# A change to a kernel

A Trainium2 kernel in raw Bass. Each change is traced through the code before it is run; then its result is given, and at the end why.

## The inputs

From the reference program:

~~~python
kernel_name = 'mk_cond_resid_d2_seqx_r2_c74ad0'
~~~

The reference program's inputs, by name, type and shape:

~~~text
x: float32 [16, 512, 512]
itok_B_0_8: int32 [16]
itok_B_0_7: int32 [16]
L0_cond_W1: float32 [10, 512, 128]
L0_cond_b1: float32 [10, 128]
L0_cond_W2: float32 [10, 128, 512]
L0_cond_b2: float32 [10, 512]
L0_cond_gamma: float32 [10, 512]
L0_cond_beta: float32 [10, 512]
L1_cond_W1: float32 [512, 2048]
L1_cond_b1: float32 [2048]
L1_cond_W2: float32 [2048, 384]
L1_cond_b2: float32 [384]
L1_cond_We: float32 [8, 2048, 128]
L1_cond_be: float32 [8, 128]
~~~

## The kernel

This version passes the check below. Parts that the changes do not touch are left out, as marked.

~~~python
import numpy as np
import concourse.bass as bass
from concourse import mybir
P = 128
class Pair:
    def __init__(self, index):
        self.index = index
    def batch(self, b):
        return self.index * 2 + b
    def count(self, per_pair, extra):
        return self.index * per_pair + extra
    def front(self, per_pair, extra):
        return (self.index - 1) * per_pair + extra
def build(nc, xT, x, lang, expert, a_w1, a_b1, a_w2, a_b2, a_gamma, a_beta,
# ... lines 15 to 18 left out
    BATCHES, TOK, D = x.shape
    HID = m_b1.shape[0] * m_b1.shape[1]
    SHARED, PART = m_w2.shape[1], m_we.shape[-1]
    LANGS, EXPERTS = a_w1.shape[0], m_we.shape[0]
    PAIRS = BATCHES // 2
    KC = D // P
    TT = TOK // P
    HC = HID // P
    GROUPS = HC // 2
    WIDE = PART + SHARED + PART
# ... lines 29 to 56 left out
    aw = sb("aw", [P, 2, 2, D], f32r)
    aw_raw = sb("aw_raw", [P, 2, 2, D], f32, "aw")
# ... lines 59 to 63 left out
    x1 = sb("x1", [P, 2, TT, D])
    resid = sb("resid", [P, 2, TT, D])
    xs = sb("xs", [P, TT, D])
    vecs = sb("vecs", [P, 3, D])
    m_bias = sb("m_bias", [P, 2, D])
# ... lines 69 to 86 left out
    w2_kept = nc.dram_tensor("w2_kept", [GROUPS, P, 2, 2, SHARED], f32r, kind="Internal").ap()
    x1_turned = nc.dram_tensor("x1_turned", [PAIRS, 2, TT, KC, P, P], f32, kind="Internal").ap()
    up_a, up_b, up_c = (nc.alloc_psum_tensor(f"up_{n}", [P, TOK], f32) for n in "abc")
    down = [nc.alloc_psum_tensor(f"down{t}", [P, D], f32) for t in range(TT)]
# ... lines 91 to 101 left out
    in_b1, in_vec, in_gamma, in_mb = (sems(n, 2) for n in ("in_b1_", "in_vec", "in_gamma", "in_mb"))
# ... lines 103 to 118 left out
    dve_xlo, dve_h0lo, b_low, dve_t = (sem(n) for n in ("dve_xlo", "dve_h0lo", "b_low", "dve_t"))
    pool_var = sem("pool_var")
    dve_u, dve_st, dve_mv, dve_var, dve_gm, dve_x1 = (
        sem(n) for n in ("dve_u", "dve_st", "dve_mv", "dve_var", "dve_gm", "dve_x1"))
    dve_out = sems("dve_out", 2)
    dve_w1, dve_w2 = sem("dve_w1"), sem("dve_w2")
    pool_c, pool_ident, aw_rounded, aw_split = sem("pool_c"), sem("pool_ident"), sem("aw_rounded"), sem("aw_split")
    pool_xb, pool_rstd, pool_res = sem("pool_xb"), sem("pool_rstd"), sem("pool_res")
# ... lines 127 to 135 left out
    pairs = [Pair(n) for n in range(PAIRS)]
    first, last_pair = pairs[0], pairs[-1]
# ... lines 138 to 145 left out
    def b21_raw(c):
        return resid[:, 0, c, :]
# ... lines 148 to 159 left out
    def vec_tile(m, b, n):
        return resid[:, 1, n, :] if m is first and b == 1 else vecs[:, n, :]
    B2, GAMMA, BETA = range(3)
    def before(i):
        return pairs[i.index - 1]
# ... lines 165 to 169 left out
    def group_done(eng, pr, b, k):
        if k % 2 == 0:
            eng.wait_ge(pe_h[b], pr.count(GROUPS // 2, k // 2 + 1))
        else:
            eng.wait_ge(pe_y[b], pr.count(2 * GROUPS, TT * (k // 2 + 1)))
    def slots_free(eng, i, b, k):
        if k >= 2:
            group_done(eng, i, b, k - 2)
        elif i is not first:
# ... lines 179 to 182 left out
    FIRST_BANKS = down, (up_b, up_c, aux, down[0])
    FIRST_B11, FIRST_B21 = (down[3], down[1]), (down[2], down[1])
    FIRST_B12, FIRST_B22 = (down[3], up_b), (aux, down[0])
    FIRST_C = up_a, down[2], down[1], up_c
    WARMING = 12, 2, 0, 0
    def three_passes(eng, bank, a_hi, a_lo, b_hi, b_lo, opens, closes):
        eng.matmul(bank, a_hi, b_hi, start=opens, stop=False, skip_group_check=True)
        eng.matmul(bank, a_hi, b_lo, start=False, stop=False, skip_group_check=True)
        return eng.matmul(bank, a_lo, b_hi, start=False, stop=closes, skip_group_check=True)
# ... lines 192 to 247 left out
    def pe_p1(eng, i, m, k):
        if i is pairs[1] and k == 0:
            eng.wait_ge(pool_w1, 3)
        elif i is not first:
# ... lines 252 to 261 left out
    def pe_p5(eng, i, m, k):
# ... lines 263 to 265 left out
        if i is pairs[1] and k == 0:
# ... lines 267 to 296 left out
    def tile_columns(pr, b, k, h, part, t):
        return g[:, b, k % 2, h, part, t * P:(t + 1) * P]
    def pe_down(eng, pr, b, k, halves=range(2)):
        opens, closes = k % 2 == 0, k % 2 == 1
        if pr is first:
            eng.wait_ge(dve_w2, k + 1)
        else:
            eng.wait_ge(dve_w2, GROUPS)
            eng.wait_ge(in_w2[k % 2], pr.count(8 * GROUPS, 16 * (k // 2 + 1)))
        eng.wait_ge(pool_e[b], pr.count(GROUPS, k + 1))
        cols = slice(b * PART, b * PART + D)
        for h in halves:
            eng.wait_ge(dve_glo[b], pr.count(2 * GROUPS, 2 * k + h + 1))
            for t in range(TT):
                if opens and h == 0:
                    if b == 1:
                        eng.wait_ge(dve_out[0], pr.count(4 * GROUPS, 2 * TT * (k // 2) + 2 * (t + 1)))
                    elif pr is first and k == 0:
                        eng.wait_ge(act_gelu, 4)
                        eng.wait_ge(act_b12, 2)
                        eng.wait_ge(dve_t, 6)
                    else:
                        eng.wait_ge(dve_out[1], pr.count(2 * GROUPS, TT * (k // 2 - 1) + t + 1))
                last = three_passes(eng, down[t][:, :], tile_columns(pr, b, k, h, HI, t), tile_columns(pr, b, k, h, LO, t),
# ... lines 321 to 326 left out
    def pe_adapter_up(eng, m, b, k, bank=aux):
        if k == 0:
            eng.wait_ge(aw_split, m.front(4, 2 * b + 1))
            if b == 0 and m is pairs[1]:
                eng.wait_ge(dve_t, 5)
# ... lines 332 to 357 left out
    def pe_first_x_part(eng, b, t, k):
# ... lines 359 to 367 left out
        if b == 1 and k == 0 and t == 3:
            eng.wait_ge(dve_x1, 1)
# ... lines 370 to 390 left out
    def pe_transpose(eng, m, b, c, bank=aux):
        for t in range(TT):
            last = eng.transpose(bank[:, t * P:(t + 1) * P], x1[:, b, t, c * P:(c + 1) * P], ident[:, :])
        last.then_inc(pe_tr[b], 1)
    def pe_first_transpose(eng, of, c, bank):
        for t in range(TT):
            col = (of == B21) * 2 * P + c * P
            last = eng.matmul(bank[:, t * P:(t + 1) * P], x1[:, 0, t, col:col + P], ident[:, :], is_transpose=True,
# ... lines 399 to 407 left out
    def pe_first_b12(eng, t):
        eng.wait_ge(dve_x1, TT + t + 1)
        for c in range(2):
            last = eng.matmul(FIRST_B12[c][:, t * P:(t + 1) * P], x1[:, 1, t, c * P:(c + 1) * P], ident[:, :],
# ... lines 412 to 435 left out
    def pe_step(eng, i, m, k):
# ... lines 437 to 443 left out
        if k % 2 == 0:
            if k >= 2:
                pe_down(eng, i, 0, k - 1)
            elif i is not first:
                pe_down(eng, before(i), 0, GROUPS - 1)
        else:
            if k >= 2:
                pe_down(eng, i, 1, k - 2)
            elif i is not first:
# ... lines 453 to 467 left out
        if k % 2 == 0:
            if k >= 2:
                pe_down(eng, i, 1, k - 2)
            elif i is not first:
                pe_down(eng, before(i), 1, GROUPS - 2)
        elif i is last_pair and k == GROUPS - 1:
# ... lines 474 to 491 left out
    def act_g(eng, i, k, tile):
# ... lines 493 to 495 left out
        elif tile == C11:
            eng.wait_ge(pe_p[2], seven(i, k + 1))
        elif tile == C12:
            eng.wait_ge(dve_c12, seven(i, k + 1))
        elif tile == C22:
# ... lines 501 to 507 left out
        eng.activation(values, source, ACT.Gelu, bias=m_b1_sb[:, j:j + 1]).then_inc(act_gelu, 1)
# ... lines 509 to 519 left out
    def act_relu(eng, m, b, bank=aux):
# ... lines 521 to 523 left out
        if m is not first:
            eng.wait_ge(pe_a2, m.count(2 * TT, b * TT))
            if b == 0:
                eng.wait_ge(dve_t, m.count(8, 0))
# ... lines 528 to 558 left out
    def act_first_b12_copy(eng, c, bank):
        eng.wait_ge(pe_tr[1], c + 1)
        eng.wait_ge(dve_t, c + 1)
# ... lines 562 to 573 left out
    def act_t_hi(eng, m, of, c):
        eng.wait_ge(dve_t, m.count(8, T_ORDER.index((of, c)) + 1))
# ... lines 576 to 583 left out
    def act_w2_hi(eng, k):
        eng.wait_ge(in_w2[k % 2], 16 * (k // 2 + 1))
        eng.copy(w2[:, k % 2, :, HI, PART:D], w2_raw[:, k % 2, :, LO, PART:D]).then_inc(act_w2hi, 1)
# ... lines 587 to 615 left out
    def act_step(eng, i, m, k):
# ... lines 617 to 620 left out
            return
        if k > 0:
            act_g(eng, i, k - 1, C21)
        elif i is not first:
            act_g(eng, before(i), GROUPS - 1, C21)
        if i is not first and k < GROUPS - 1 and (k > 0 or before(i) is not first):
            load_w1(eng, i, k + 1)
        act_seed_b(eng, i, k)
        if k > 0:
            act_keep_p5(eng, i, k)
        if k == 1:
            act_keep_u2(eng, i, k)
        if i is first and k % 2 == 1:
            act_w2_hi(eng, k - 1)
        if k == 0 and before(i) is first:
            act_next_blocks(eng, i)
        if k == 0 and i is not first:
            if before(i) is not first:
                for c in range(2):
                    act_t_hi(eng, i, T3, c)
            for c in range(2):
                act_block_hi(eng, i, B22, c)
            if before(i) is first:
                load_w1(eng, i, k + 1)
                for c in range(2):
                    act_t_hi(eng, i, T3, c)
            act_keep_p5(eng, i, k)
            if m:
                act_aw_hi(eng, m, 0, 0)
            act_keep_u2(eng, i, k)
            for c in range(2):
                act_t_hi(eng, i, T4, c)
        if m:
            if k in (2, 4):
                act_relu(eng, m, k // 2 - 1)
            if k in (1, 2, 3):
                b, c = ADAPTER_UP[k]
                act_xT_hi(eng, m, b, c)
                act_xT_hi(eng, m, b, c + 1)
            if k > 0 and k in ADAPTER_WEIGHTS:
                act_aw_hi(eng, m, *ADAPTER_WEIGHTS[k])
            if k == GROUPS - 1:
                for c in range(2):
                    act_block_hi(eng, m, B11, c)
                if i is not first:
                    load_w1(eng, m, 0)
        if k > 1:
            act_keep_u2(eng, i, k)
        if i is first and k == GROUPS - 1:
            act_w1_hi(eng, k + 1)
        act_g(eng, i, k, C11)
        if i is first and k < GROUPS - 1:
            act_w1_hi(eng, k + 1)
        if m and k == GROUPS - 1:
            for c in range(2):
                act_t_hi(eng, m, T1, c)
        if m and k == 0:
            act_xT_hi(eng, m, 0, 0)
            act_xT_hi(eng, m, 0, 1)
        act_g(eng, i, k, C12)
        if i is first and k == GROUPS - 1:
            act_w2_hi(eng, k)
        act_g(eng, i, k, C22)
        if i is first and k in (3, 5):
            act_w2_hi(eng, k)
        if m and k == GROUPS - 1 and i is not first:
            act_next_blocks(eng, m)
    def dve_sum_c12(eng, i, k):
        eng.wait_ge(pe_p[3], seven(i, k + 1))
        eng.wait_ge(act_u2, seven(i, k + 1))
        eng.tensor_tensor(u2[:, :], up_c[:, :], u2[:, :], ALU.add).then_inc(dve_c12, 1)
    def dve_sum_c22(eng, i, k):
        eng.wait_ge(pe_p[7], seven(i, k + 1))
        eng.wait_ge(act_p5, seven(i, k + 1))
        eng.tensor_tensor(q[:, :], up_b[:, :], q[:, :], ALU.add).then_inc(dve_c22, 1)
    def dve_g_lo(eng, i, k, tile):
        b, h = ((0, 0), (1, 0), (1, 1), (0, 1))[tile]
        eng.wait_ge(act_ghi[b], i.count(2 * GROUPS, 2 * k + h + 1))
        eng.tensor_tensor(g[:, b, k % 2, h, LO, :], g_raw[:, b, k % 2, h, LO, :],
                          raw(g[:, b, k % 2, h, HI, :]), ALU.subtract).then_inc(dve_glo[b], 1)
# ... lines 701 to 723 stand in the diff
        eng.wait_ge(act_xhi, m.front(2 * KC, b * KC + k + 1))
        eng.tensor_tensor(tile[:, LO, :], values[:, LO, :], raw(tile[:, HI, :]), ALU.subtract).then_inc(dve_xlo, 1)
    def dve_h0_lo(eng, m, b):
        tile, values = h0_tile(m, b)
        eng.wait_ge(act_h0hi, m.front(2, b + 1))
        eng.tensor_tensor(tile[:, LO, :], values[:, LO, :], raw(tile[:, HI, :]), ALU.subtract).then_inc(dve_h0lo, 1)
    def dve_add_adapter(eng, m, b, t, bank):
        n = b * TT + t + 1
        eng.wait_ge(pe_a2, m.count(2 * TT, n))
        eng.wait_ge(pool_xb, m.front(4 * TT, 2 * n))
        eng.tensor_tensor(x1[:, b, t, :], bank[:, :], x1[:, b, t, :], ALU.add).then_inc(dve_u, 1)
    def dve_moments(eng, m, b, t):
        n = b * TT + t + 1
        eng.wait_ge(dve_u, m.front(2 * TT, n))
        eng.bn_stats(stats[:, :], x1[:, b, t, :]).then_inc(dve_st, 1)
        eng.wait_ge(dve_st, m.count(2 * TT, n))
        eng.memset(spare[:, :], 0.0)
        eng.bn_aggr(mean_var[:, b, t, :], stats[:, :]).then_inc(dve_mv, 1)
        eng.wait_ge(dve_mv, m.count(2 * TT, n))
        eng.tensor_scalar(var_eps[:, n - 1:n], mean_var[:, b, t, 1:2], EPS, None, ALU.add).then_inc(dve_var, 1)
        if t == 0:
            eng.wait_ge(in_gamma[b], m.count(16, 16))
        eng.scalar_tensor_tensor(out=x1[:, b, t, :], in0=x1[:, b, t, :], scalar=mean_var[:, b, t, 0:1],
                                 in1=vec_tile(m, b, GAMMA), op0=ALU.subtract, op1=ALU.mult).then_inc(dve_gm, 1)
    def dve_b2_lo(eng):
        low = slice(LOW_ROW, B2_ROWS)
        eng.wait_ge(pool_b2hi, 1)
        eng.tensor_tensor(b2_row[low, HI, :], b2_row_raw[low, LO, :], raw(b2_row[low, HI, :]),
                          ALU.subtract).then_inc(dve_b2lo, 1)
    def dve_first_x_beta(eng, t):
        eng.wait_ge(pe_x, t + 1)
        if t == 0:
            eng.wait_ge(in_vec[0], 16)
        eng.tensor_tensor(x1[:, 0, t, :], FIRST_BANKS[0][t][:, :], vec_tile(first, 0, BETA),
                          ALU.add).then_inc(dve_first_beta, 1)
    def dve_first_moments(eng, b, t, bank):
        n = b * TT + t + 1
        eng.wait_ge(pe_a2, n)
        eng.bn_stats(stats[:, :], bank[:, :]).then_inc(dve_st, 1)
        eng.wait_ge(dve_st, n)
        eng.memset(spare[:, :], 0.0)
        eng.bn_aggr(mean_var[:, b, t, :], stats[:, :]).then_inc(dve_mv, 1)
        eng.wait_ge(dve_mv, n)
        if t == 0:
            eng.wait_ge(in_gamma[b], 16)
        eng.scalar_tensor_tensor(out=bank[:, :], in0=bank[:, :], scalar=mean_var[:, b, t, 0:1],
                                 in1=vec_tile(first, b, GAMMA), op0=ALU.subtract, op1=ALU.mult).then_inc(dve_gm, 1)
    def dve_first_finish(eng, b, t, bank):
        n = b * TT + t + 1
        if b == 0:
            eng.wait_ge(dve_first_beta, t + 1)
        else:
            eng.wait_ge(pool_first_beta, t + 1)
        eng.wait_ge(pool_rstd, n)
        eng.wait_ge(dve_gm, n)
        eng.scalar_tensor_tensor(out=x1[:, b, t, :], in0=bank[:, :], scalar=rstd[:, n - 1:n],
                                 in1=x1[:, b, t, :], op0=ALU.mult, op1=ALU.add).then_inc(dve_x1, 1)
    def dve_finish(eng, m, b, t):
        n = b * TT + t + 1
        eng.wait_ge(pool_rstd, m.count(2 * TT, n))
        eng.wait_ge(dve_gm, m.count(2 * TT, n))
        eng.scalar_tensor_tensor(out=x1[:, b, t, :], in0=x1[:, b, t, :], scalar=rstd[:, n - 1:n],
                                 in1=xs[:, t, :], op0=ALU.mult, op1=ALU.add).then_inc(dve_x1, 1)
    def dve_finishes(eng, m, k):
        if m and k - 1 in ADAPTER_DOWN:
            b, t = ADAPTER_DOWN[k - 1]
            dve_finish(eng, m, b, t)
            dve_finish(eng, m, b, t + 1)
    def dve_turn(eng, m, b, t):
        n = b * TT + t + 1
        eng.wait_ge(dve_x1, m.count(2 * TT, n))
        if b == 0 and t == 0:
            eng.wait_ge(pe_a1, m.count(2 * KC, 2 * KC))
        if b == 1 and t % 2 == 0:
            eng.wait_ge(kept_turned[0][t // 2], m.front(16 * Q, 16 * Q))
        eng.transpose(turned[:, t, :, :], x1[:, b, t, :].rearrange("p (j r) -> p j r", r=B32)).then_inc(dve_turned, 1)
    def dve_turns(eng, m, b, t):
        dve_turn(eng, m, b, t)
        dve_turn(eng, m, b, t + 1)
    def dve_b_lo(eng, m, of, c, bank=None):
# ... lines 804 to 807 left out
    def dve_t1(eng, m, c):
        block_landed(eng, m, B12, c)
        eng.wait_ge(b_low, b_count(m, B11, c))
        eng.tensor_tensor(t1[:, c, :], b12[:, c, :], t1[:, c, :], ALU.subtract).then_inc(dve_t, 1)
# ... lines 812 to 815 left out
    def dve_first_t1(eng, c):
        eng.wait_ge(act_kept, c + 1)
        eng.wait_ge(act_first_b12, c + 1)
        eng.tensor_tensor(t1[:, c, :], FIRST_B12[c][:, :], t1[:, c, :], ALU.subtract).then_inc(dve_t, 1)
    def dve_first_t4(eng, c):
        eng.wait_ge(pe_first, 4)
        eng.wait_ge(act_kept, 2 + c + 1)
        eng.wait_ge(dve_t, T_ORDER.index((T2, c)) + 1)
        eng.tensor_tensor(bo_raw[:, T4, c, LO, :], b21_raw(c), t2_raw(c), ALU.subtract).then_inc(dve_t, 1)
# ... lines 825 to 828 left out
    def dve_t3(eng, m, c, bank=None):
# ... lines 830 to 836 left out
        eng.tensor_tensor(bo_raw[:, T3, c, LO, :], source, b12[:, c, :], ALU.subtract).then_inc(dve_t, 1)
    def dve_t2(eng, m, c, bank=None):
# ... lines 839 to 843 left out
        eng.wait_ge(dve_t, m.count(8, c + 1))
        source = block_raw(B22, c) if bank is None else bank[:, :]
        eng.tensor_tensor(t2_raw(c), source, t1[:, c, :], ALU.subtract).then_inc(dve_t, 1)
    def dve_t4(eng, m, c):
        block_landed(eng, m, B21, c)
        eng.wait_ge(pe_p[4], seven(m, 0))
        eng.wait_ge(dve_t, m.count(8, T_ORDER.index((T2, c)) + 1))
        eng.tensor_tensor(bo_raw[:, T4, c, LO, :], block_raw(B21, c), t2_raw(c), ALU.subtract).then_inc(dve_t, 1)
    def dve_weight_sums(eng, k):
        w, n = w1_raw[:, k % 2, LO], 0
        eng.wait_ge(in_w1raw[k % 2], 48 * (k // 2 + 1))
        eng.tensor_tensor(w[:, S1, :], a21[:, k % 2, :], w[:, A22, :], ALU.add).then_inc(dve_s, 1)
# ... lines 856 to 864 left out
    def dve_w2_lo(eng, k):
        eng.wait_ge(act_w2hi, k + 1)
        eng.tensor_tensor(w2[:, k % 2, :, LO, PART:D], w2_raw[:, k % 2, :, LO, PART:D],
                          raw(w2[:, k % 2, :, HI, PART:D]), ALU.subtract).then_inc(dve_w2, 1)
# ... lines 869 to 997 left out
    def dve_step(eng, i, m, k):
        if i is first:
            if k == 1:
                dve_second_step(eng, i, m)
            elif k > 1:
# ... lines 1003 to 1006 left out
            dve_g_lo(eng, i, k - 1, C21)
        else:
            dve_g_lo(eng, before(i), GROUPS - 1, C21)
        if k == 0:
            dve_next_blocks(eng, i)
        if m and last:
            for c in range(2):
                dve_b_lo(eng, m, B11, c)
        if m:
            if k in (2, 4):
                dve_h0_lo(eng, m, k // 2 - 1)
            if k in (2, 3):
                b, c = ADAPTER_UP[k]
                dve_xT_lo(eng, m, b, c)
                dve_xT_lo(eng, m, b, c + 1)
        if k == 1 or k > 2:
            dve_g_lo(eng, i, k - 1, C12)
            dve_g_lo(eng, i, k - 1, C22)
        if k % 2 == 0:
            if k >= 2:
                dve_down_sum(eng, i, 0, k - 1)
        else:
            if k >= 2:
                dve_down_sum(eng, i, 1, k - 2)
            else:
                dve_down_sum(eng, before(i), 1, GROUPS - 1)
        if k == 2:
            dve_g_lo(eng, i, k - 1, C12)
            dve_g_lo(eng, i, k - 1, C22)
        if m and k == 5:
            dve_turns(eng, m, 0, 2)
            dve_finish(eng, m, *ADAPTER_DOWN[k - 1])
            dve_sum_c12(eng, i, k)
            b, t = ADAPTER_DOWN[k - 1]
            dve_finish(eng, m, b, t + 1)
        elif m and k == 4:
            dve_sum_c12(eng, i, k)
            dve_finishes(eng, m, k)
        else:
            dve_finishes(eng, m, k)
        if m and k in (5, 6):
            dve_turns(eng, m, 1, 2 * (k - 5))
        if m and k == 1:
            dve_xT_lo(eng, m, 0, 2)
            dve_xT_lo(eng, m, 0, 3)
        if m and last:
            for c in range(2):
                dve_t1(eng, m, c)
        if not (m and k in (4, 5)):
            dve_sum_c12(eng, i, k)
        dve_sum_c22(eng, i, k)
        dve_g_lo(eng, i, k, C11)
        if m and k == 0:
            dve_xT_lo(eng, m, 0, 0)
            dve_xT_lo(eng, m, 0, 1)
        if k == 0:
            dve_g_lo(eng, before(i), GROUPS - 1, C12)
            dve_g_lo(eng, before(i), GROUPS - 1, C22)
        if m and k in ADAPTER_DOWN:
            b, t = ADAPTER_DOWN[k]
            dve_add_adapter(eng, m, b, t, up_a)
            dve_add_adapter(eng, m, b, t + 1, up_c)
            dve_moments(eng, m, b, t)
            dve_moments(eng, m, b, t + 1)
        if m and k == 4:
            dve_turns(eng, m, 0, 0)
        if m and last:
            for c in range(2):
                dve_t2(eng, m, c)
            for c in range(2):
                dve_b_lo(eng, m, B21, c)
        if not m and last:
            dve_g_lo(eng, i, k, C12)
            dve_g_lo(eng, i, k, C22)
    def pool_aw_lo(eng, m, b, n):
        tile, values = aw_tile(m, b, n)
        eng.wait_ge(aw_rounded, m.front(4, 2 * b + n + 1))
        eng.tensor_tensor(tile[:, LO, :], values[:, LO, :], raw(tile[:, HI, :]), ALU.subtract).then_inc(aw_split, 1)
    def pool_biases(eng, m, b, t):
        n = 2 * (b * TT + t)
# ... lines 1087 to 1099 stand in the diff
    def pool_b2_hi(eng):
        eng.wait_ge(in_b2[0], 32)
        eng.tensor_tensor(b2_row[:, HI, :], b2_row_raw[:, LO, :], ones[0:B2_ROWS, 0, :].to_broadcast([B2_ROWS, TOK]),
                          ALU.mult).then_inc(pool_b2hi, 1)
    def pool_first_x_beta(eng, t):
        eng.wait_ge(in_first_x[t], 16)
        if t == 0:
            eng.wait_ge(in_vec[1], 16)
        eng.tensor_tensor(x1[:, 1, t, :], x1[:, 1, t, :], vec_tile(first, 1, BETA), ALU.add).then_inc(pool_first_beta, 1)
    def pool_first_w1_lo(eng, n):
        if n < 2:
            s = slice(n * A22, n * A22 + 2)
            eng.wait_ge(act_first_w, n + 1)
        else:
            s = slice(A11, A22) if n == 2 else slice(A22, S3 + 1)
            eng.wait_ge(act_w1hi, GROUPS)
        eng.tensor_tensor(w1[:, 0, LO, s, :], w1_raw[:, 0, LO, s, :], raw(w1[:, 0, HI, s, :]),
                          ALU.subtract).then_inc(pool_w1, 1)
    def pool_rsqrt(eng, m, b, t):
        n = b * TT + t + 1
        if m is first:
            eng.wait_ge(dve_mv, n)
            eng.tensor_scalar(var_eps[:, n - 1:n], mean_var[:, b, t, 1:2], EPS, None, ALU.add).then_inc(pool_var, 1)
            eng.wait_ge(pool_var, n)
        else:
            eng.wait_ge(dve_var, m.front(2 * TT, n))
        eng.tensor_tensor(rstd[:, n - 1:n], var_eps[:, n - 1:n], minus_half[:, :], ALU.pow).then_inc(pool_rstd, 1)
# ... lines 1127 to 1140 stand in the diff
        cols = slice(0, PART) if b == 0 else slice(D, WIDE)
        return w2[:, k % 2, :, HI, cols], w2[:, k % 2, :, LO, cols], w2_raw[:, k % 2, :, LO, cols]
    def pool_expert(eng, i, b, k):
        hi, lo, values = expert_tiles(b, k)
        eng.wait_ge(in_e[b][k % 2], i.count(8 * GROUPS, 16 * (k // 2 + 1)))
        if expert_hi_made_by_act(i, b, k):
            eng.wait_ge(act_eh[b], k + b)
        else:
            by_act = 0 if i is first and k == 0 else b + 1
            eng.tensor_copy(hi, values).then_inc(pool_eh[b], 1)
            eng.wait_ge(pool_eh[b], i.count(GROUPS, k + 1) - by_act)
        eng.tensor_tensor(lo, values, raw(hi), ALU.subtract).then_inc(pool_e[b], 1)
    def pool_t_lo(eng, m, of, c):
        eng.wait_ge(act_thi, m.count(8, T_ORDER.index((of, c)) + 1))
        eng.tensor_tensor(bo[:, of, c, LO, :], t_values(of, c), raw(bo[:, of, c, HI, :]),
                          ALU.subtract).then_inc(t_low[of], 1)
    def pool_weight_sums(eng, k):
        w, n = w1_raw[:, k % 2, LO], 4 * max(0, k - 2)
        eng.wait_ge(in_w1raw[k % 2], 48 * (k // 2 + 1))
        eng.tensor_tensor(w[:, S1, :], a21[:, k % 2, :], w[:, A22, :], ALU.add).then_inc(pool_s, 1)
        eng.tensor_tensor(w[:, S3, :], w[:, A11, :], a21[:, k % 2, :], ALU.subtract).then_inc(pool_s, 1)
        eng.wait_ge(pool_s, n + 1)
        eng.tensor_tensor(w[:, S2, :], w[:, S1, :], w[:, A11, :], ALU.subtract).then_inc(pool_s, 1)
        eng.wait_ge(pool_s, n + 3)
        eng.tensor_tensor(w[:, S4, :], w[:, A12, :], w[:, S2, :], ALU.subtract).then_inc(pool_s, 1)
    def pool_roots(eng, m, k):
        if k - 1 in ADAPTER_DOWN:
            b, t = ADAPTER_DOWN[k - 1]
            pool_rsqrt(eng, m, b, t)
            pool_rsqrt(eng, m, b, t + 1)
    def pool_first_step(eng, i, m, k):
        if k == 0:
            for c in range(2):
                pool_t_lo(eng, i, T1, c)
            return
        if k == 1:
# ... lines 1177 to 1191 stand in the diff
            pool_expert(eng, i, 0, 2)
# ... lines 1193 to 1199 stand in the diff
        if k % 2 == 1:
            pool_expert(eng, i, 0, k - 1)
            pool_expert(eng, i, 1, k - 1)
        else:
            pool_expert(eng, i, 1, k - 1)
        if k == 5:
            pool_biases(eng, m, 1, 2)
            pool_biases(eng, m, 1, 3)
        if k == 4:
            eng.wait_ge(aw_split, m.front(4, 3))
            pool_aw_lo(eng, m, 1, 1)
# ... lines 1211 to 1217 stand in the diff
            pool_expert(eng, i, 0, k)
            pool_expert(eng, i, 1, k)
        elif k % 2 == 1:
            pool_expert(eng, i, 0, k)
    def pool_step(eng, i, m, k):
        if i is first:
            pool_first_step(eng, i, m, k)
            return
        if k == 0:
            if before(i) is not first:
                pool_t_lo(eng, i, T3, 0)
                pool_t_lo(eng, i, T3, 1)
            pool_t_lo(eng, i, T4, 0)
            pool_t_lo(eng, i, T4, 1)
            if m:
                pool_aw_lo(eng, m, 0, 0)
        if m:
            pool_roots(eng, m, k)
        if k % 2 == 1:
            pool_expert(eng, i, 0, k - 1)
            pool_expert(eng, i, 1, k - 1)
        elif k > 0:
            pool_expert(eng, i, 1, k - 1)
        if m and k == 2:
            pool_aw_lo(eng, m, 1, 0)
        if k in (1, 2):
            for t in range(TT):
                pool_residual(eng, i, k - 1, t)
        if m:
            if k == 1:
                pool_aw_lo(eng, m, 0, 1)
                pool_expert(eng, i, 0, 1)
            if k in (1, 2):
                pool_biases(eng, m, 0, 2 * (k - 1))
                pool_biases(eng, m, 0, 2 * (k - 1) + 1)
            if k == 4:
                pool_aw_lo(eng, m, 1, 1)
            if k in (4, 5):
                pool_biases(eng, m, 1, 2 * (k - 4))
                pool_biases(eng, m, 1, 2 * (k - 4) + 1)
            if k == GROUPS - 1:
                for of, c in T_ORDER[:2]:
                    pool_t_lo(eng, m, of, c)
        if k % 2 == 1 and not (m and k == 1):
            pool_expert(eng, i, 0, k)
        if k == GROUPS - 1:
            pool_expert(eng, i, 1, k)
            if m:
                for of, c in T_ORDER[2:4]:
                    pool_t_lo(eng, m, of, c)
    def load_xT(eng, m, b, k):
        if m is not first:
            eng.wait_ge(pe_a1, m.count(2 * KC, b * KC + k // 2 * 2))
            if b == 0 and k < 2 and m is not pairs[1]:
                eng.wait_ge(b_low, m.count(6, 0))
                eng.wait_ge(dve_t, m.count(8, 0))
        eng.dma_start(xT_tile(m, b, k)[1][:, LO, :], xT[m.batch(b), k, :, :]).then_inc(in_xT[b][k], 16)
    def load_aw(eng, m, b, n, language):
        if m is not first:
            if n == 0:
                eng.wait_ge(pe_a1, m.count(2 * KC, b * KC))
            else:
                eng.wait_ge(pe_a2, m.count(2 * TT, b * TT))
        src = a_w1 if n == 0 else a_w2
        eng.dma_start(aw_tile(m, b, n)[1][:, LO, :], src[language, :, :]).then_inc(in_aw[b][n], 16)
    def load_first_aw(eng, language):
        halves = slice(0, D // 2), slice(D // 2, D)
        for s, landed in zip(halves, (in_aw[0][0], in_first_aw)):
            eng.dma_start(aw_tile(first, 0, 0)[1][:, LO, s], a_w1[language, :, s]).then_inc(landed, 16)
    def load_b1(eng, m, b, language):
        if m is not first:
            eng.wait_ge(act_h0, m.count(2, b - 1))
        eng.dma_start(a_b1_sb[:, b:b + 1], a_b1[language, :, :]).then_inc(in_b1[b], 16)
    def load_biases(eng, m, b, language):
        if m is pairs[1] and b == 0:
            eng.wait_ge(dve_first_beta, TT)
        elif m is not first:
            eng.wait_ge(pool_xb, m.front(4 * TT, 2 * b * TT))
        for n, src in ((B2, a_b2), (BETA, a_beta)):
            eng.dma_start(vec_tile(m, b, n), src[language, :, :].to_broadcast([P, D])).then_inc(in_vec[b], 16)
# ... lines 1298 to 1304 left out
    def load_first_x(eng):
        for t in range(TT):
            eng.dma_start(x1[:, 1, t, :], x[1, t * P:(t + 1) * P, :]).then_inc(in_first_x[t], 16)
    def load_first_beta(eng, b, language):
        eng.dma_start(vec_tile(first, b, BETA), a_beta[language, :, :].to_broadcast([P, D])).then_inc(in_vec[b], 16)
    def load_gamma(eng, m, b, language):
        if m is not first:
            eng.wait_ge(dve_gm, m.count(2 * TT, b * TT))
        eng.dma_start(vec_tile(m, b, GAMMA), a_gamma[language, :, :].to_broadcast([P, D])).then_inc(in_gamma[b], 16)
    def load_x(eng, m, b, ts=range(TT)):
        for t in ts:
            if m is not first:
                eng.wait_ge(dve_x1, m.count(2 * TT, (b - 1) * TT + t + 1))
            eng.dma_start(xs[:, t, :], x[m.batch(b), t * P:(t + 1) * P, :]).then_inc(in_x[b][t], 16)
    def load_expert_bias(eng, m, b, expert_id):
        eng.wait_ge(pool_res, m.count(2 * TT, 0))
        eng.dma_start(m_bias[:, b, SHARED:D], m_be[expert_id, :, :].to_broadcast([P, PART])).then_inc(in_mb[b], 16)
# ... lines 1322 to 1345 left out
    def load_w2_raw(eng, k):
# ... lines 1347 to 1350 left out
        eng.dma_start(w2_raw[:, k % 2, :, LO, PART:D], m_w2_groups[k, :, :, :]).then_inc(in_w2[k % 2], 16)
    def keep_w2(eng, k):
        eng.wait_ge(dve_w2, k + 1)
        eng.dma_start(raw(w2_kept[k, :, :, :, :]), raw(w2[:, k % 2, :, :, PART:D])).then_inc(kept_w2[k % 2], 16)
    def load_w2(eng, i, k):
# ... lines 1356 to 1358 left out
        eng.dma_start(raw(w2[:, k % 2, :, :, PART:D]), raw(w2_kept[k, :, :, :, :])).then_inc(in_w2[k % 2], 16)
    def load_experts(eng, k, experts):
        for b in range(2):
            cols = slice(0, PART) if b == 0 else slice(D, WIDE)
# ... lines 1363 to 1366 left out
        eng.wait_ge(dve_turned, m.front(2 * TT, b * TT + 2 * half + 2))
        blocks = x1_turned[m.index, b, ts].rearrange("t c (j i) (q e) -> q i (t c j) e", j=Q, q=Q)
        for q in range(Q):
            source = turned[q * B32:(q + 1) * B32, ts].rearrange("p t j e -> p (t j) e")
            eng.dma_start(blocks[q], source).then_inc(kept_turned[b][half], 16)
    def wait_kept(eng, m, b):
        for half in range(2):
            eng.wait_ge(kept_turned[b][half], m.front(16 * Q, 16 * Q))
    def load_blocks(eng, m, of):
        b, k = TURNED[of]
        wait_kept(eng, m, b)
        if of == B12:
            eng.wait_ge(dve_t, m.count(8, 0))
        elif of == B11:
            eng.wait_ge(dve_t, m.count(8, 0))
            eng.wait_ge(t_low[T1], m.count(2, 0))
        else:
            wait_kept(eng, m, 1 - b)
        for c in range(2):
            block = block_raw(of, c).rearrange("p (t n) -> p t n", t=TT)
            source = x1_turned[m.index, b, :, k + c].rearrange("t p n -> p t n")
            eng.dma_start(block, source).then_inc(in_turned[b][k + c], 16)
    def store(eng, i, b):
        for t in range(TT):
            if b == 0:
                eng.wait_ge(dve_out[0], i.count(4 * GROUPS, 3 * GROUPS + 2 * (t + 1)))
            else:
                eng.wait_ge(dve_out[1], i.count(2 * GROUPS, 3 * GROUPS // 2 + t + 1))
            eng.dma_start(out[i.batch(b), t * P:(t + 1) * P, :], resid[:, b, t, :]).then_inc(out_done[b][t], 16)
    def language_of(eng, m, b):
        return eng.value_load(lang[0:1, m.batch(b):m.batch(b) + 1], min_val=0, max_val=LANGS - 1)
    def expert_ids(eng, i):
        return [eng.value_load(expert[0:1, i.batch(b):i.batch(b) + 1], min_val=0, max_val=EXPERTS - 1) for b in range(2)]
    def sp_early(eng, m, language):
        load_xT(eng, m, 0, 0)
        load_xT(eng, m, 0, 1)
        load_aw(eng, m, 0, 0, language)
    def sp_pair(eng, i, m, after, ids):
        experts, language_a = ids
        for k in range(GROUPS):
            if i is first:
                if k == 0:
                    eng.wait_ge(pe_a1, 2 * KC)
                    eng.wait_ge(pe_a2, 2 * TT)
                    sp_early(eng, m, language_a)
                else:
                    if k == 4:
                        load_aw(eng, m, 1, 1, language_b)
                    load_w1_raw(eng, k + 1)
                    if k == 5:
                        first_w2(eng, k, experts)
                        keep_turned(eng, m, 0, 0)
                        keep_turned(eng, m, 0, 1)
                    if k == 1:
                        load_xT_pair(eng, m, 0, 2)
                    if k < GROUPS - 1:
                        keep_w1(eng, k)
                if k == 1 or k % 2 == 0 and k > 0:
                    keep_w2(eng, k - 1)
            elif m:
                if k == 1:
                    load_xT_pair(eng, m, 0, 2)
                if k == 5:
                    keep_turned(eng, m, 0, 0)
                    keep_turned(eng, m, 0, 1)
            if m and k == 6:
                load_blocks(eng, m, B11)
                keep_turned(eng, m, 1, 0)
            if i is first and k == 3:
                first_w2(eng, k, experts)
            if m:
                if k == 0:
                    load_aw(eng, m, 0, 1, language_a)
                    load_b1(eng, m, 0, language_a)
                    load_biases(eng, m, 0, language_a)
                    load_x(eng, m, 0)
                    load_gamma(eng, m, 0, language_a)
                    if i is first:
                        language_b = language_of(eng, m, 1)
                if k == 3:
# ... lines 1447 to 1453 stand in the diff
                    if i is not first:
                        load_aw(eng, m, 1, 1, language_b)
                    load_gamma(eng, m, 1, language_b)
                    load_x(eng, m, 1, (2, 3))
            if i is not first and k == 0:
                load_xT_pair(eng, m, 0, 0)
                store(eng, before(i), 0)
                if m:
                    language_b = language_of(eng, m, 1)
            if m and k == 2:
                load_xT_pair(eng, m, 1, 2)
            if m and i is not first and k == 6:
                keep_turned(eng, m, 1, 1)
                load_blocks(eng, m, B12)
            if k % 2 == 0 and (i is not first or k > 0):
                if i is first:
                    load_w2_raw(eng, k)
                else:
                    load_w2(eng, i, k)
                load_experts(eng, k, experts)
            if i is first and k == 6:
                keep_turned(eng, m, 1, 1)
            if m and k == GROUPS - 1:
                if i is first:
                    load_blocks(eng, m, B12)
                    load_w2_raw(eng, k)
                    load_experts(eng, k, experts)
                load_blocks(eng, m, B22)
                load_blocks(eng, m, B21)
            if i is first:
                if k == GROUPS - 1:
                    keep_w2(eng, k - 1)
                    keep_w1(eng, k)
            elif k % 2 == 1:
                load_w2(eng, i, k)
                load_experts(eng, k, experts)
            if i is not first and k == 1:
                store(eng, before(i), 1)
            if m and k == 1:
                load_xT_pair(eng, m, 1, 0)
                load_aw(eng, m, 1, 0, language_b)
            if m and k == 2:
                next_experts = expert_ids(eng, m)
                next_language = language_of(eng, after, 0) if after else None
            if after and k == GROUPS - 1:
                load_aw(eng, after, 0, 0, next_language)
        if i is first:
            keep_w2(eng, GROUPS - 1)
            keep_w1(eng, GROUPS)
        return (next_experts, next_language) if m else None
    def first_w2(eng, k, experts):
        keep_w2(eng, k - 1)
        load_w2_raw(eng, k)
        load_experts(eng, k, experts)
    def load_xT_pair(eng, m, b, k):
        if m:
            load_xT(eng, m, b, k)
            load_xT(eng, m, b, k + 1)
    def run(eng, step):
        for n, i in enumerate(pairs):
            for k in range(GROUPS):
                step(eng, i, pairs[n + 1] if n + 1 < PAIRS else None, k)
    with nc.Block() as block:
        @block.sync
        def _(eng):
            language = language_of(eng, first, 0)
            load_first_aw(eng, language)
            load_first_beta(eng, 0, language)
            load_first_b2(eng, language)
            load_b1(eng, first, 0, language)
            load_aw(eng, first, 0, 1, language)
            load_gamma(eng, first, 0, language)
            for k in range(KC):
                load_xT(eng, first, 1, k)
            load_w1_raw(eng, 0)
            eng.dma_start(m_b1_sb[:, :], m_b1).then_inc(in_const, 16)
            load_w1_raw(eng, 1)
            load_first_x(eng)
            load_w2_raw(eng, 0)
            experts = expert_ids(eng, first)
# ... lines 1534 to 1536 left out
            for b in range(2):
                eng.dma_start(m_bias[:, b, 0:SHARED], m_b2.to_broadcast([P, SHARED])).then_inc(in_mb[b], 16)
                load_expert_bias(eng, first, b, experts[b])
            ids = experts, language_of(eng, pairs[1], 0)
            for n, i in enumerate(pairs):
                ids = sp_pair(eng, i, pairs[n + 1] if n + 1 < PAIRS else None,
                              pairs[n + 2] if n + 2 < PAIRS else None, ids)
# ... lines 1544 to 1549 left out
        def _(eng):
# ... lines 1551 to 1566 left out
            eng.wait_ge(dve_x1, TT)
# ... lines 1568 to 1608 left out
        def _(eng):
# ... lines 1610 to 1654 left out
            act_xT_hi(eng, pairs[1], 0, 0)
            act_seed_b(eng, first, 1)
            act_aw_hi(eng, pairs[1], 0, 0)
            act_xT_hi(eng, pairs[1], 0, 1)
# ... lines 1659 to 1663 left out
        def _(eng):
# ... lines 1665 to 1690 left out
            dve_xT_lo(eng, pairs[1], 0, 0)
            dve_aw_lo(eng, pairs[1], 0, 0)
            dve_xT_lo(eng, pairs[1], 0, 1)
# ... lines 1694 to 1727 left out
def kernel(x, itok_B_0_8, itok_B_0_7, L0_cond_W1, L0_cond_b1, L0_cond_W2, L0_cond_b2,
# ... lines 1729 to 1732 left out
    B, S, D = x.shape
    L, _, A = L0_cond_W1.shape
    HID = L1_cond_W1.shape[1]
    E, _, PART = L1_cond_We.shape
    KC, HC = D // P, HID // P
    c = np.ascontiguousarray
    arrays = {
# ... lines 1740 to 1746 left out
        "a_b2": c(np.asarray(L0_cond_b2).reshape(L, 1, D)),
        "a_gamma": c(np.asarray(L0_cond_gamma).reshape(L, 1, D)),
        "a_beta": c(np.asarray(L0_cond_beta).reshape(L, 1, D)),
# ... lines 1750 to 1752 left out
        "m_b2": c(np.asarray(L1_cond_b2).reshape(1, D - PART)),
        "m_we": c(np.asarray(L1_cond_We).reshape(E, HC // 2, 2, P, PART).transpose(0, 1, 3, 2, 4)),
        "m_be": c(np.asarray(L1_cond_be).reshape(E, 1, PART)),
# ... lines 1756 to 1759 left out
    out = nc.dram_tensor("out", (B, S, D), mybir.dt.float32, kind="ExternalOutput").ap()
    build(nc, *args, out)
    return run_bass_kernel_spmd(nc, [arrays], core_ids=[0]).results[0]["out"]
~~~

## The check

Each version is built for the chip and then run in the instruction-level simulator with its race detector on. The run must end, and the outputs must be finite and agree with the reference within bounds. A version can fail by a data race, a semaphore race, a deadlock, NaN or inf, wrong values, a read of memory that it has not written, or a refusal by the build. The simulator fills memory that was never written with NaN and refuses most reads of bytes that still belong to an earlier tile.

## Change 1, to the kernel above

~~~diff
--- before.py
+++ after.py
@@ -701,23 +701,19 @@
     def dve_down_sum(eng, pr, b, k):
         for t in range(TT):
             eng.wait_ge(pe_y[b], pr.count(2 * GROUPS, TT * (k // 2) + t + 1))
-            before_sum = resid
-            if pr is first and k == 1:
-                eng.wait_ge(dve_x1, b * TT + t + 1)
-                before_sum = x1
-            elif k == (3 if pr is first else 1):
+            if k == 1:
                 eng.wait_ge(pool_res, pr.count(2 * TT, b * TT + t + 1))
             if b == 0:
                 if k > 1:
                     eng.wait_ge(dve_out[0], pr.count(4 * GROUPS, 2 * TT * (k // 2 - 1) + 2 * (t + 1)))
-                eng.tensor_tensor(resid[:, 0, t, SHARED:D], down[t][:, 0:PART], before_sum[:, 0, t, SHARED:D],
+                eng.tensor_tensor(resid[:, 0, t, SHARED:D], down[t][:, 0:PART], resid[:, 0, t, SHARED:D],
                                   ALU.add).then_inc(dve_out[0], 1)
-                eng.tensor_tensor(resid[:, 0, t, 0:SHARED], down[t][:, PART:D], before_sum[:, 0, t, 0:SHARED],
+                eng.tensor_tensor(resid[:, 0, t, 0:SHARED], down[t][:, PART:D], resid[:, 0, t, 0:SHARED],
                                   ALU.add).then_inc(dve_out[0], 1)
             else:
                 if k > 1:
                     eng.wait_ge(dve_out[1], pr.count(2 * GROUPS, TT * (k // 2 - 1) + t + 1))
-                eng.tensor_tensor(resid[:, 1, t, :], down[t][:, :], before_sum[:, 1, t, :],
+                eng.tensor_tensor(resid[:, 1, t, :], down[t][:, :], resid[:, 1, t, :],
                                   ALU.add).then_inc(dve_out[1], 1)
     def dve_xT_lo(eng, m, b, k):
         tile, values = xT_tile(m, b, k)
@@ -1087,13 +1083,11 @@
         eng.wait_ge(in_x[b][t], m.front(16, 16))
         if t == 0:
             eng.wait_ge(in_vec[b], 16 + m.front(32, 32))
+            eng.wait_ge(pool_res, m.count(2 * TT, (b - 1) * TT))
             if m is pairs[1]:
                 eng.wait_ge(pe_tr[b], KC)
             else:
-                eng.wait_ge(pool_res, m.count(2 * TT, (b - 1) * TT))
                 eng.wait_ge(dve_turned, m.front(2 * TT, 0))
-        if m is pairs[1]:
-            eng.wait_ge(dve_out[b], (2 - b) * (t + 1))
         eng.tensor_tensor(x1[:, b, t, :], xs[:, t, :], vec_tile(m, b, B2), ALU.add).then_inc(pool_xb, 1)
         eng.wait_ge(pool_xb, m.front(4 * TT, n + 1))
         eng.tensor_tensor(xs[:, t, :], xs[:, t, :], vec_tile(m, b, BETA), ALU.add).then_inc(pool_xb, 1)
@@ -1127,14 +1121,11 @@
     def pool_residual(eng, i, b, t):
         eng.wait_ge(dve_x1, i.count(2 * TT, 2 * TT))
         eng.wait_ge(in_mb[b], i.count(16, 32))
-        if i is not first:
+        if i is first:
+            eng.wait_ge(dve_t, 8)
+        else:
             eng.wait_ge(out_done[b][t], i.count(16, 0))
         eng.tensor_tensor(resid[:, b, t, :], x1[:, b, t, :], m_bias[:, b, :], ALU.add).then_inc(pool_res, 1)
-    def pool_first_bias(eng, b):
-        for t in range(TT):
-            eng.wait_ge(in_mb[b], 32)
-            eng.wait_ge(dve_out[b], (2 - b) * (t + 1))
-            eng.tensor_tensor(resid[:, b, t, :], resid[:, b, t, :], m_bias[:, b, :], ALU.add).then_inc(pool_res, 1)
     def expert_hi_made_by_act(i, b, k):
         return i is first and (1 - b) <= k <= 1
     def expert_tiles(b, k):
@@ -1177,15 +1168,19 @@
             pool_expert(eng, i, 0, 1)
             eng.wait_ge(aw_split, m.front(4, 1))
             pool_aw_lo(eng, m, 0, 1)
+            for t in range(TT):
+                pool_residual(eng, i, 0, t)
+            pool_biases(eng, m, 0, 0)
             pool_expert(eng, i, 1, 0)
             pool_weight_sums(eng, 3)
+            pool_biases(eng, m, 0, 1)
             return
         if k == 2:
-            pool_biases(eng, m, 0, 0)
-            pool_biases(eng, m, 0, 1)
             pool_expert(eng, i, 1, 1)
             pool_biases(eng, m, 0, 2)
             pool_biases(eng, m, 0, 3)
+            for t in range(TT):
+                pool_residual(eng, i, 1, t)
             return
         pool_roots(eng, m, k)
         if k == 3:
@@ -1193,7 +1188,6 @@
             pool_weight_sums(eng, 4)
             pool_expert(eng, i, 1, 2)
             pool_expert(eng, i, 0, 3)
-            pool_first_bias(eng, 0)
             return
         if k == 4:
             pool_biases(eng, m, 1, 0)
@@ -1211,7 +1205,6 @@
         pool_weight_sums(eng, k + 1)
         if k == 4:
             pool_biases(eng, m, 1, 1)
-            pool_first_bias(eng, 1)
         if k == GROUPS - 1:
             pool_first_w1_lo(eng, 2)
             pool_first_w1_lo(eng, 3)
@@ -1447,7 +1440,6 @@
                     load_b1(eng, m, 1, language_b)
                     load_biases(eng, m, 1, language_b)
                     load_x(eng, m, 1, (0, 1))
-                if k == (6 if i is first else 3):
                     for b in range(2):
                         load_expert_bias(eng, m, b, next_experts[b])
                 if k == 4:
~~~

### Trace

**Step 1: the hunks.**
- `dve_down_sum`: the first pair's k == 1 sum now reads `resid` (not `x1`) and waits on `pool_res`. The k == 3 wait for the first pair goes.
- `pool_biases`: for m == pairs[1], the `pool_res` wait replaces the `dve_out[b]` wait.
- `pool_residual`: the first pair gains `dve_t` >= 8. `pool_first_bias` disappears.
- `pool_first_step`, k == 1 and 2: residuals for b = 0 and b = 1 enter, and `pool_biases(0,0)`, `(0,1)` move from step 2 into step 1.
- `pool_first_step`, k == 3 and 4: the `pool_first_bias` calls go.
- `sp_pair`: `load_expert_bias` for m moves from k == 6 to k == 3 while i is first.

**Step 2: values of the sum.** Before, the first pair computed x1 + down(k=1), then + `m_bias`, then later sums. Now `pool_residual` writes `resid = x1 + m_bias`, and all four odd-k sums add to `resid`. `m_bias[:, b, :]` is [P, D], with 0:SHARED from `m_b2` and SHARED:D from `m_be`. For b = 0 the sum adds `down[t][:, 0:PART]` to columns SHARED:D and the rest to 0:SHARED, as before. Each term is included once, so only the rounding order differs. Each sum reads one PSUM tensor and one SBUF tensor, which is legal. The new Pool work touches SBUF only.

**Step 3: the count in the k == 1 wait.** TT = 4, from `FIRST_BANKS[0][t]` over four down banks. For pr first, b = 0, the waits are `pool_res` >= 1, 2, 3, 4; for b = 1 they are 5, 6, 7, 8. Pool issues b = 0 t = 0..3 at step 1 and b = 1 t = 0..3 at step 2, so the numbering matches. For pair 1 the counts are 9..16, as before. At k = 3 the sum waits on `dve_out[0]` >= 2(t+1) or `dve_out[1]` >= t+1, which orders the DVE read after the preceding DVE write. At k = 5 and 7 the same form applies. The missing k == 3 `pool_res` wait is not needed, since no Pool write now falls between the sums.

**Step 4: may Pool overwrite `resid` this early?** During the first pair `resid[:, 0, c, :]` is `b21_raw(c)`, and `resid[:, 1, n, :]` holds the vectors for b == 1.
- For b = 1, the gamma tile is read by `dve_first_moments`. `dve_first_finish` then waits `dve_gm`, and `pool_residual` waits `dve_x1` >= 8, so all eight gamma reads are complete. The beta tile is read by `pool_first_x_beta`, whose `pool_first_beta` is awaited by the finish for b = 1; `dve_x1` 8 covers that too.
- For b = 0, `dve_first_t4` reads `b21_raw(c)` and increments `dve_t`. Do the eight increments include both T4 reads? Two each of T1, T2, T3, T4 make 8, and `T_ORDER` is used with `m.count(8, ...)`, so a value of 8 means every T tile is written. `dve_first_t4` also waits `act_kept` >= 2 + c + 1, so ACT's writes of those bytes are ordered too.

One gap remains: whether the hi and lo forms of B21 for the first pair are read from the bank or from `resid`. The bodies of `dve_b_lo` and the first-pair calls are left out. `FIRST_B21` names banks, and `dve_b_lo` takes a `bank` argument, so the printed lines show no later read of `resid`.

**Step 5: `x1` overwritten by `pool_biases`.** For m = pairs[1], b = 0, t = 0: `pool_res` >= 8 - 4 = 4, then `pe_tr[0]` >= KC. The four residuals that read `x1[:, 0, ...]` have completed at 4. For b = 1, t = 0 at step 4: `pool_res` >= 8, then `pe_tr[1]` >= 4. DVE no longer reads `x1` in the sum, so the dropped `dve_out` wait has no read left to protect. The PE transposes of x1 remain behind `pe_tr`. The t = 1..3 calls come after t = 0 on the same queue, behind those waits.

**Step 6: inputs of the earlier `pool_biases(0,0)` and `(0,1)`.** They need `in_x[0][t]` >= 16. `load_x(m, 0)` sits in SP step 0 and waits `dve_x1` >= 5..8. They need `in_vec[0]` >= 48: 16 from `load_first_beta(0)` and 32 from `load_biases`, also in SP step 0, waiting `dve_first_beta` >= 4. In SP step 0, before those waits, stand only `pe_a1` >= 8, `pe_a2` >= 8 and `act_h0` >= 1. None of these comes from Pool step 1. The inputs arrive.

**Step 7: can Pool step 1 block a producer it needs?** The new waits are `dve_t` >= 8, `dve_x1` >= 8 and `in_mb[0]` >= 32. The last is two initial DMAs. Pool work now behind them is `pool_expert(1, 0)` and `pool_weight_sums(3)`. Does DVE need either before T4? Expert (1, 0) feeds `pe_down(1, 0)`, which PE issues at step 2. Sums 3 feed the k = 3 weights. T4 belongs to the first pair's operands and is needed by the k = 1 products; `act_relu(m, 0)` at ACT step 2 already waits `dve_t` >= 8. The exact place of T4 in the DVE list is left out. With the printed consumers, it precedes everything depending on the delayed Pool work.

**Step 8: DVE against Pool at steps 2 and 3.** DVE step 2 reaches `dve_down_sum(first, 0, 1)` and needs `pool_res` 1..4, issued early in Pool step 1. DVE step 3 needs 5..8 at the end of Pool step 2. Before that, Pool passes `pool_weight_sums(3)`, which needs `in_w1raw[1]` >= 96, loaded at SP step 2. SP step 1 ends on `pe_a1` >= 12, the adapter-up of b = 0, which PE performs by step 1. `keep_w2(0)` and `keep_w2(1)` want `dve_w2` 1 and 2, neither needing the b = 1 residual. Pool step 2 then runs `pool_expert(1,1)`, with its hi tile from ACT (`act_eh[1]` >= 2), and biases (0,2), (0,3). There is no edge back to DVE's b = 1 sum.

**Step 9: SP step 3.** `load_expert_bias` waits `pool_res` >= 8 for m = pairs[1], so every first-pair read of `m_bias` is complete before the DMA writes it. In the same block `load_x(m, 1, (0, 1))` already waits `dve_x1` >= 9 and 10, produced after Pool's roots of step 3, hence after `pool_res` 8. The new wait adds no cycle. `next_experts` is assigned at k == 2, before use. On `in_mb`, 32 is awaited by residuals that must finish before the third increment is issued, and pair 1 waits for 48. No mixed increments meet a wait.

**Step 10: stores and later pairs.** `store` for pair 0 waits `dve_out[0]` >= 24 + 2(t+1) and `dve_out[1]` >= 12 + t + 1, and the totals of 32 and 16 are unchanged. Pair 1's residual still waits `out_done`. For m after pairs[1] the `pool_res` wait still stands ahead of `dve_turned`. Both are plain waits on counts that Pool and DVE have already issued by then.

**Step 11: weighing.** No race, cycle or value error follows from the printed lines. The riskiest new access is Pool's write of `resid[:, 0, c, :]` over B21; it is closed by `eng.wait_ge(dve_t, 8)` together with `dve_x1` >= 8, apart from unseen readers of B21. The version is forecast to pass.

Verdict before the run: it passes the check (chance of passing: 80 in 100).

### Result

The version passed the check. It also gave the right result on a Trainium2 chip.

## Why change 1 passed

A near version failed with a data race:

~~~text
RaceCondition: Single-core race (core 0)
WRITE(resid_69) without proper synchronization with prior op READ(resid_69) which is DVE instruction #71, but this WRITE is only synchronized with DVE instructions through #60.
Prior Instruction I-13434 : DVE TensorTensor wait:S[dve_t]>=3 out=[dt.float32@bo_raw_54_set+6656:[[14336, 128], [1, 512]]] in=[dt.float32@resid_69_set:[[4096, 128], [1, 512]], dt.float32@h0_raw_63_set:[[1024, 128], [1, 512]]] op=AluOpType.subtract  update:S[dve_t]++1
[cut]
~~~

From that version to this one:

~~~diff
--- before.py
+++ after.py
@@ -1122,5 +1122,7 @@
         eng.wait_ge(dve_x1, i.count(2 * TT, 2 * TT))
         eng.wait_ge(in_mb[b], i.count(16, 32))
-        if i is not first:
+        if i is first:
+            eng.wait_ge(dve_t, 8)
+        else:
             eng.wait_ge(out_done[b][t], i.count(16, 0))
         eng.tensor_tensor(resid[:, b, t, :], x1[:, b, t, :], m_bias[:, b, :], ALU.add).then_inc(pool_res, 1)
~~~

The place most easily broken is Pool's first write of `resid[:, 0, c, :]`. In the first pair those bytes are still `b21_raw(c)`, and `dve_first_t4` reads them. `pool_residual` waits for `dve_x1` >= 8 and `in_mb[b]` >= 32, and neither count covers the T4 subtractions.

The near version lacked `eng.wait_ge(dve_t, 8)`. Its message names the pair: a write of `resid_69` against DVE instruction #71, a TensorTensor that reads `resid_69` into `bo_raw`, waits for `dve_t` >= 3 and increments `dve_t`. The write was ordered only through DVE #60. That matches `dve_first_t4`: operands `b21_raw(c)` and `t2_raw(c)`, output `bo_raw[:, T4, c, LO, :]`.

`dve_t` counts eight T tiles per pair, so 8 includes both T4 reads. `dve_first_t4` itself waits for `act_kept`, so the ACT work that this count marks is ordered too.

In the kernel before the change, the first pair's first write of sums over B21 in that `resid` half was DVE's own k == 1 sum from `x1`. In that pair Pool wrote there only in `pool_first_bias`, after `dve_out[b]`.

The deciding rule comes from the message and the code: a write from another engine needs a wait that covers the last reader of the old contents. This version passed in the simulator and on the chip.

The trace in hindsight. The forecast was right. Step 4 decided it: it found the alias `b21_raw(c)` and closed it with the count of 8 on `dve_t`. Recounted, 4 and 8 for `pool_res`, 48 for `in_vec[0]`, 96 for `in_w1raw[1]`, 12 for `pe_a1` and 9 and 10 for `dve_x1` all hold. Steps 7 and 8 rested on left-out lines for the place of T4 and for adapter-up finishing "by step 1"; step 9 did so for "Pool's roots of step 3". The pass shows no deadlock there, without confirming those exact places. It also settles step 4's doubt: no unseen reader of B21 in `resid` races with the write.

To carry over. When a write moves earlier into a buffer that carries other data under an alias, list the alias's readers on every engine and check that the writer's waits count past the last one; here `dve_x1` did not cover the T4 reads and `dve_t` did.
